# A change to a kernel

A Trainium2 kernel in raw Bass for eight cores. Each change is traced through the code before it is run; then its result is given, and at the end why.

## The inputs

From the reference program:

~~~python
kernel_name = 'mk_sandwich_d1_jaxref_1024_826f98'
def setup_inputs(seed: int = 0):
    np.random.seed(seed)
    _w = jnp.asarray
    def _L0_attn_setup():
        import math
        import jax, jax.numpy as jnp
        import numpy as np
        N_HEAD = 16
        STEP_DIM = 4
        def _make_mask(T):
            m = jnp.tril(jnp.ones((T, T), dtype=jnp.float32))
            cols = jnp.arange(T)
            keep_col = cols % STEP_DIM != STEP_DIM - 1
            return m * keep_col[None, :].astype(jnp.float32)
        key = jax.random.key(seed)
        ks = jax.random.split(key, 9)
        B, T, C = (2, 2048, 1024)
        s = 1.0 / math.sqrt(C)
        return {'x': jax.random.normal(ks[0], (B, T, C), dtype=jnp.float32), 'Wq': jax.random.normal(ks[1], (C, C), dtype=jnp.float32) * s, 'bq': jnp.zeros((C,), dtype=jnp.float32), 'Wk': jax.random.normal(ks[2], (C, C), dtype=jnp.float32) * s, 'bk': jnp.zeros((C,), dtype=jnp.float32), 'Wv': jax.random.normal(ks[3], (C, C), dtype=jnp.float32) * s, 'bv': jnp.zeros((C,), dtype=jnp.float32), 'Wp': jax.random.normal(ks[4], (C, C), dtype=jnp.float32) * s, 'bp': jnp.zeros((C,), dtype=jnp.float32)}
    _L0_attn_in = _L0_attn_setup()
    def _L0_ffn_setup():
        import jax, jax.numpy as jnp
        import numpy as np
        NUM_OPS, B, T, D = (8, 8, 512, 1024)
        key = jax.random.key(seed)
        k1, k2, k3, k4 = jax.random.split(key, 4)
        x = jax.random.normal(k1, (B, T, D), dtype=jnp.float32)
        W = jax.random.normal(k2, (NUM_OPS, D, D), dtype=jnp.float32) * 0.02
        b = jnp.zeros((NUM_OPS, D), dtype=jnp.float32)
        logits = 0.001 * jax.random.normal(k3, (NUM_OPS,), dtype=jnp.float32)
        u = jax.random.uniform(k4, (NUM_OPS,), dtype=jnp.float32, minval=1e-06, maxval=1.0 - 1e-06)
        return {'x': x, 'W': W, 'b': b, 'logits': logits, 'u': u}
    _L0_ffn_in = _L0_ffn_setup()
    _d = {
        "L0_attn_x": _L0_attn_in["x"],
        "L0_attn_Wq": _L0_attn_in["Wq"],
        "L0_attn_bq": _L0_attn_in["bq"],
        "L0_attn_Wk": _L0_attn_in["Wk"],
        "L0_attn_bk": _L0_attn_in["bk"],
        "L0_attn_Wv": _L0_attn_in["Wv"],
        "L0_attn_bv": _L0_attn_in["bv"],
        "L0_attn_Wp": _L0_attn_in["Wp"],
        "L0_attn_bp": _L0_attn_in["bp"],
        "L0_ffn_W": _L0_ffn_in["W"],
        "L0_ffn_b": _L0_ffn_in["b"],
        "L0_ffn_logits": _L0_ffn_in["logits"],
        "L0_ffn_u": _L0_ffn_in["u"],
    }
    _x0 = _d["L0_attn_x"]
    _d["L0_attn_x"] = jax.random.normal(jax.random.fold_in(jax.random.key(seed), 1), (4, 4096, 1024), dtype=_x0.dtype)
    del _x0
    return _d
~~~

## The kernel

This version passes the check below. Parts that the changes do not touch are left out, as marked.

~~~python
import numpy as np
import ml_dtypes
import concourse.bass as bass
import concourse.mybir as mybir
from concourse.bass_utils import run_bass_kernel_spmd
from concourse.bass_core_rust import IndirectOffsetOnAxis
F32 = mybir.dt.float32
BF16 = mybir.dt.bfloat16
I32 = mybir.dt.int32
AF = mybir.ActivationFunctionType
ALU = mybir.AluOpType
AX = mybir.AxisListType
B, T, C, H, D = 4, 4096, 1024, 16, 64
KT = 3072
TQ = 2048
NT = 4
# ... lines 17 to 20 left out
BAND = 86
N0 = [0, 84, 170, 256, 340, 426]
DIAG = [[0], [1], [2, 5], [3, 4]]
def host_masks(r):
    m = np.zeros((128, 6, BAND), dtype=np.float32)
    for j in range(6):
        key = 128 * j + np.arange(128)
        pos = 4 * (key // 3) + key % 3
# ... lines 29 to 58 stand in the diff
    return {"K": 1.32, "Q": 1.73, "V": 1.73, "N": 0.5, "C": 0.3, "O": 1.73, "F": 1.73}[u[0]]
# ... lines 60 to 84 left out
def post_units():
    o = [pairs([("O", s, eh) for eh in range(2)]) for s in range(16)]
    f = [pairs([("F", s, eh) for eh in range(2)]) for s in range(16)]
# ... lines 88 to 95 stand in the diff
    out = []
# ... lines 97 to 105 left out
    return sum(w for _, _, w, _ in STEPS[s][1]) / 512
# ... lines 107 to 115 left out
TILES = token_tiles()
# ... lines 117 to 125 left out
def job_us(kind, key):
# ... lines 127 to 129 left out
    if kind in ("qk", "pv"):
        s = key if kind == "qk" else key[0]
        return (0.431 if kind == "pv" and key[1] == 2 else 0.2155) * step_us(s)
# ... lines 133 to 154 stand in the diff
           ("wv", 0, 0): 45.0, ("wv", 0, 1): 50.0, ("wk", 1, 0): 57.0, ("wk", 1, 1): 64.0,
# ... lines 156 to 162 stand in the diff
        jobs[kind, key] = (engine, job_us(kind, key), LANDS.get(kind, LAG.get(engine, 0.0)) if engine == "sp" else LAG.get(engine, 0.0),
                           [a for a in after if a is not None])
# ... lines 165 to 172 left out
        what, row, _, _ = TILES[i]
# ... lines 174 to 193 left out
    for kind, part in stream:
        u, c0, c1 = part
        after = []
# ... lines 197 to 222 left out
        for v in part_units(u) if c1 == slots(u) else ():
# ... lines 224 to 250 left out
            elif v[0] == "F":
                s = v[1]
                job("dve", "fadd", v[1:], ("made", v), ("final", s - 1) if s else None)
                if v[2]:
                    job("dve", "fstat", s, ("fadd", v[1:]))
                    job("pool", "froot", s, ("fstat", s))
# ... lines 257 to 266 stand in the diff
    job("pool", "biasrow", 0, ("made", ("O", 3, 1)))
    job("pool", "biasrow", 1, ("bcol", 0), ("biasrow", 0))
    job("sp", "brow", 0, ("biasrow", 1))
    for s in range(4):
# ... lines 271 to 281 stand in the diff
            *((("evict", ("K", 2 * t, e)), ("evict", ("K", 2 * t + 1, e)), ("evict", ("Q", t, e))) if opens else ()))
        job("act", "exp", s, ("qk", s), ("exp", s - 1) if s else None, ("pv", (s - 4, 1)) if s >= 4 else None,
# ... lines 284 to 290 stand in the diff
            ("ones", 0) if opens and t == 3 else None,
            *[("evict", ("V", p[0] // 3, p[0] % 3, 0)) for p in parts if k == 0])
        if which[1:]:
# ... lines 294 to 316 stand in the diff
            jobs[kind, key][3].append((kind, before))
    return jobs, lead, fills, attention
URGENT = {"ycopy": 1.7, "evict": 1.9, "exp": -1.6, "mask": 10.3, "bound": 5.0, "cmax": 2.8, "croot": 8.8,
# ... lines 320 to 328 left out
def lay_out(jobs, lead, fills, attention):
    landed = {("token", i): x for i, x in LOADED.items()}
    landed.update({("weight", w): x for w, x in WEIGHTS.items()})
    free = {e: 0.0 for e in ("pe", "dve", "act", "pool", "sp")}
    queue = {e: [] for e in free}
    open_ = {e: {} for e in free}
    left, follow = {}, {}
    streams = [list(attention), lead + [x for f in fills for x in f]]
# ... lines 337 to 343 stand in the diff
    shape = [True]
    def settle(k):
        engine, _, _, after = jobs[k]
# ... lines 347 to 353 left out
        landed[k] = x
# ... lines 355 to 358 left out
    for k, (_, _, _, after) in jobs.items():
# ... lines 360 to 363 left out
    for k in list(jobs):
        if not left[k] and k not in landed:
# ... lines 366 to 371 stand in the diff
        t = tile[at[0]]
# ... lines 373 to 376 left out
    while total > len(landed) - len(LOADED) - len(WEIGHTS):
        best = None
        for e in open_:
            if e == "pe":
# ... lines 381 to 387 stand in the diff
                continue
            for k, x in open_[e].items():
                rank = (max(x, free[e]), x - URGENT.get(k[0], 0.0), e, k)
                if best is None or rank[:2] < best[:2]:
                    best = rank
        if best is None:
            raise ValueError("nothing can go on: " + str([s[a:a + 2] for s, a in zip(streams, at)]))
# ... lines 395 to 418 stand in the diff
    sp.append((-393.5, "consts", 1))
    sp.append((-389.5, "consts", 2))
    dve.append((-400.0, "fixed", 0))
# ... lines 422 to 440 stand in the diff
    pool.append((landed["made", ("V", 7, 2, 1)] + 0.5, "bf", 0))
    sp.append((landed["made", ("V", 7, 2, 1)] + 0.5, "biases", 0))
    return [sorted(q, key=lambda item: item[0]) for q in (pe, dve, act, pool, sp)]
PE_Q, DVE_Q, ACT_Q, POOL_Q, SP_Q = make_order()
def numbers(queue, *kinds):
    out = {}
    for _, kind, key in queue:
        if kind in kinds:
            out[key] = len(out) + 1
    return out
UNITS = [u for _, kind, part in PE_Q if kind == "unit" and part[1] == 0
         for u in (part[0][1:] if part[0][0] == "P" else part[:1])]
# ... lines 453 to 462 left out
NEGC_N = numbers(DVE_Q, "negc")
BOUND_N = {}
for _, _kind, _key in DVE_Q:
# ... lines 466 to 470 left out
def build_nc():
# ... lines 472 to 483 left out
    bf_d = nc.dram_tensor("bf", [8, C], F32, kind="ExternalInput").ap()
# ... lines 485 to 491 stand in the diff
# ... lines 492 to 509 left out
    def over(name, shape, dt, home, skip=0):
        return nc.alloc_sbuf_tensor_at(name, shape, dt, offset=place[home] + skip)
    Ksb = sb("Ksb", [128, 8, 8, 384], BF16)
    Vsb = sb("Vsb", [128, 24, 1040], BF16)
    QY = sb("QY", [128, NT, 8, 512], BF16)
    wkb = sb("wkb", [128, 8, C], BF16)
    wqb = sb("wqb", [128, 8, C], BF16)
    wvb = sb("wvb", [128, 8, C], BF16)
    Pr = sb("Pr", [128, 4, 2, 512], BF16)
    fmA = sb("fmA", [128, 8, 384], BF16)
    fmB = sb("fmB", [128, 8, 384], BF16)
    yev = [sb(f"yev{i}", [65, C], F32) for i in range(2)]
    zb = sb("zb", [64, C], F32)
    bvb = sb("bvb", [128, C], F32)
    ksq = sb("ksq", [128, 2048], BF16)
    mk = sb("mk_sb", [128, 6, BAND], BF16)
# ... lines 526 to 542 left out
    negc = sb("negc", [128, 32], F32)
    zr = sb("zr", [128, 2, 8], F32)
    zi = sb("zi", [128, 2, 8], F32)
# ... lines 546 to 554 left out
    wpb = over("wpb", [128, 8, C], BF16, "wqb")
    wfb = over("wfb", [128, 8, C], BF16, "wkb")
# ... lines 557 to 560 left out
    xr = [over(f"xr{i}", [128, C], F32, "fmA", 4096 * i) for i in range(3)] + [over("xr3", [128, C], F32, "ksq")]
    ln3 = over("ln3", [128, C], BF16, "bvb")
    ln3T = [over("ln3Ta", [128, 8, 128], BF16, "bvb", 2048), ln3Tb]
    brow = over("brow", [128, 2, C], BF16, "QY")
    bsel = over("bsel", [128, 128], BF16, "QY", 4096)
# ... lines 566 to 578 stand in the diff
# ... lines 579 to 613 left out
    s_negc = sem("s_negc")
    s_qk = sem("s_qk")
    s_exp = sem("s_exp")
    s_mask = sem("s_mask")
    s_pv = sem("s_pv")
    s_pvhalf = sem("s_pvhalf")
    s_pairhalf = sem("s_pairhalf")
    s_ycopy = sem("s_ycopy")
    s_ycopyb = sem("s_ycopyb")
# ... lines 623 to 628 stand in the diff
# ... lines 629 to 632 left out
    s_x1 = sem("s_x1")
# ... lines 634 to 636 left out
    s_ln3 = sem("s_ln3")
    s_turn = [sem(f"s_turn{i}") for i in range(2)]
# ... lines 639 to 647 left out
    s_ot = sem("s_ot")
    s_ft = sem("s_ft")
    s_tzbn = sem("s_tzbn")
    s_tzst = sem("s_tzst")
    s_tzlog = sem("s_tzlog")
# ... lines 653 to 658 left out
    s_tln = sem("s_tln")
# ... lines 660 to 662 left out
# ... lines 663 to 668 stand in the diff
            return (s_eva, EVA_N[u]) if u in EVA_N else (s_evd, EVD_N[u])
        if u[0] == "N":
            return s_norm, NORM_N[u]
        if u[0] == "C":
            return s_cmax, CMAX_N[u[1:]]
        return (s_zadd, ZADD_N[u[1:]]) if u[0] == "O" else (s_fadd, FADD_N[u[1:]])
    def fm_view(i):
        _, _, slot, col = TILES[i]
# ... lines 677 to 681 left out
    def tensor_engine():
        PE = nc.tensor
# ... lines 684 to 759 left out
        def unit(part):
# ... lines 761 to 780 left out
            else:
                _, n0, h = u
                a, b = (0, 8) if h == 2 else (4 * h, 4 * h + 4)
                PE.wait_ge(s_bnd, BOUND_N[n0, h] + (4 if h == 2 else 3))
                mm = PE.matmul(ps[:, a:b], cbf[:, 32:160], prodm[:, a:b], start=True, stop=True)
# ... lines 786 to 793 stand in the diff
            for c, n0, w, off in parts:
# ... lines 795 to 800 left out
        def qk_ready(t, e):
            for u in (("K", 2 * t), ("K", 2 * t + 1), ("Q", t)):
                for last in (e - 1, e):
                    ev_sem, ev_n = evicted((*u, last))
# ... lines 805 to 815 stand in the diff
                    PE.wait_ge(s_fixed, 4)
                if k > 0:
                    PE.wait_ge(s_ycopy, k)
                    PE.wait_ge(s_ycopyb, k)
            if masked(s):
                PE.wait_ge(s_mask, MASK_N[s])
            else:
# ... lines 823 to 830 stand in the diff
                pv_ready(s)
            for i, (c, n0, w, off) in enumerate(parts):
                stop = ends and i == len(parts) - 1
                if part == 2:
                    for hd in range(2):
# ... lines 836 to 842 stand in the diff
                    h = 2 * hp + hd
# ... lines 844 to 893 stand in the diff
        for _, kind, key in PE_Q:
# ... lines 895 to 898 left out
            elif kind == "qk":
# ... lines 900 to 907 stand in the diff
        V = nc.vector
# ... lines 909 to 987 left out
            V.tensor_scalar(out=cc[:, a:b], in0=pj[UNIT_N["C", n, which] % 2][:, a:b], scalar1=1e-12, scalar2=None,
                            op0=ALU.max).then_inc(s_cmax, 1)
# ... lines 990 to 995 left out
        def select():
# ... lines 997 to 1008 left out
            V.tensor_scalar(out=gsc[:, 18:19], in0=gsc[:, 17:18], scalar1=-1024.0, scalar2=8192.0,
                            op0=ALU.mult, op1=ALU.add).then_inc(s_sel, 1)
            V.tensor_scalar(out=gidx[:], in0=gsc[:, 17:18], scalar1=-1.0, scalar2=8.0,
                            op0=ALU.mult, op1=ALU.add).then_inc(s_sel, 1)
            V.wait_ge(s_sel, 6)
# ... lines 1014 to 1032 stand in the diff
            if u == ("O", 0, 0):
# ... lines 1034 to 1085 left out
        def final(s):
# ... lines 1087 to 1090 left out
            V.scalar_tensor_tensor(out=sml[:, s % 4, 1:2], in0=st[:, 12:13], scalar=st[:, 15:16],
                                   in1=sml[:, s % 4, 0:1], op0=ALU.mult, op1=ALU.add).then_inc(s_fin, 1)
        def finish(s):
            x = xr[s % 4]
            V.wait_ge(s_fin, 2 * s + 2)
# ... lines 1096 to 1109 stand in the diff
            V.scalar_tensor_tensor(out=x, in0=tail_ps[j], scalar=st[:, 15:16], in1=x,
                                   op0=ALU.mult, op1=ALU.add).then_inc(s_tx, 1)
            V.tensor_tensor(out=st[:, 48:49], in0=st[:, 12:13], in1=st[:, 15:16], op=ALU.mult).then_inc(s_tx, 1)
# ... lines 1113 to 1117 left out
            V.wait_ge(s_txst, 2 * j + 1)
# ... lines 1119 to 1132 stand in the diff
                V.scalar_tensor_tensor(out=half, in0=tail_ps[j][:, eh, :], scalar=tst[:, j, 47:48], in1=half,
                                       op0=ALU.mult, op1=ALU.add).then_inc(s_tfin, 1)
        for _, kind, key in DVE_Q:
# ... lines 1136 to 1195 left out
    def scalar_engine():
        A = nc.scalar
# ... lines 1198 to 1220 left out
        def croot(key):
# ... lines 1222 to 1225 left out
            A.activation(out=cc[:, a:b], in_=cc[:, a:b], func=AF.Exp, scale=0.5, bias=cst[:, 1:2]).then_inc(s_croot, 1)
# ... lines 1227 to 1253 stand in the diff
            A.wait_ge(s_txlog, j + 1)
            A.activation(out=st[:, 31:32], in_=st[:, 30:31], func=AF.Exp, scale=-0.5).then_inc(s_txroot, 1)
# ... lines 1256 to 1270 stand in the diff
            A.wait_ge(s_tflog, j + 1)
            A.activation(out=st[:, 47:48], in_=st[:, 46:47], func=AF.Exp, scale=-0.5).then_inc(s_tfroot, 1)
            A.wait_ge(s_tfroot, 3 * j + 1)
            A.activation(out=st[:, 51:52], in_=st[:, 44:45], func=AF.Identity, bias=st[:, 48:49],
                         scale=st[:, 47:48]).then_inc(s_tfroot, 1)
# ... lines 1276 to 1282 stand in the diff
                A.wait_ge(s_tfin, 2 * j + eh + 1)
                A.activation(out=half, in_=half, func=AF.Identity, bias=tst[:, j, 52:53],
                             scale=1.0).then_inc(s_tdone, 1)
        for _, kind, key in ACT_Q:
# ... lines 1287 to 1305 left out
            elif kind == "ycopyb":
                ycopyb(key)
# ... lines 1308 to 1322 stand in the diff
# ... lines 1323 to 1327 left out
    def pool_engine():
        G = nc.gpsimd
# ... lines 1330 to 1350 left out
        def x1root(s):
            G.wait_ge(s_xstat, s + 1)
            root(xst[:, s % 2, :], s_xroot)
        def froot(s):
# ... lines 1355 to 1368 stand in the diff
            G.dma_start(out=wpb[:, 4 * h:4 * h + 4, :],
# ... lines 1370 to 1385 left out
        for _, kind, key in POOL_Q:
# ... lines 1387 to 1407 left out
            elif kind == "wp":
                G.wait_ge(s_unit, UNIT_N["Q", 3, 7])
                load_rows(0)
                load_rows(1)
# ... lines 1412 to 1418 stand in the diff
            else:
                G.wait_ge(s_unit, UNIT_N["V", 7, 2, 1])
                G.indirect_dma_start(out=bfb[:], out_offset=None, in_=bf_d,
                                     in_offset=IndirectOffsetOnAxis(gidx[:, 0:1], 0)).then_inc(s_bf, 16)
    def sync_engine():
        S = nc.sync
# ... lines 1425 to 1446 left out
        for _, kind, key in SP_Q:
# ... lines 1448 to 1460 left out
# ... lines 1461 to 1476 stand in the diff
                S.wait_ge(s_bf, 16)
                S.dma_start(out=bcol[:, 1, :], in_=bfb[0:1, :]).then_inc(s_bcol, 16)
# ... lines 1479 to 1486 left out
            elif kind == "resid":
                if key == 0:
                    S.wait_ge(s_unit, UNIT_N["V", 7, 2, 1])
                if key >= 4:
# ... lines 1491 to 1516 stand in the diff
# ... lines 1517 to 1564 left out
~~~

## The check

Each version is built for the chip and then run in the instruction-level simulator with its race detector on. The run must end, and the outputs must be finite and agree with the reference within bounds. A version can fail by a data race, a semaphore race, a deadlock, NaN or inf, wrong values, a read of memory that it has not written, or a refusal by the build. The simulator fills memory that was never written with NaN and refuses most reads of bytes that still belong to an earlier tile.

## Change 1, to the kernel above

~~~diff
--- before.py
+++ after.py
@@ -29,30 +29,45 @@
         query = 2 * (N0[j] + np.arange(BAND)) + r
         m[:, j, :] = pos[:, None] <= query[None, :]
     return np.ascontiguousarray(m.reshape(128, 6 * BAND))
-def steps_of(t):
-    full = [[(c, 0, 512, 0)] for c in range(6 * t)]
-    diag = []
-    for js in DIAG:
-        off, parts = 0, []
-        for j in js:
-            parts.append((6 * t + j, N0[j], 512 - N0[j], off))
-            off += 512 - N0[j]
-        diag.append(parts)
-    return full + diag
+PASSES = [(t, hp, 0, 512) for t in range(NT) for hp in range(8)][:-1] + [
+    (3, 7, 0, 256), (3, 7, 256, 384), (3, 7, 384, 512)]
+def width(k):
+    return PASSES[k][3] - PASSES[k][2]
+def steps_of(t, q0, q1):
+    if q1 - q0 == 512:
+        blocks = [[c] for c in range(6 * t)] + [[6 * t + j for j in js] for js in DIAG]
+        first = [[(c, N0[c - 6 * t] if c >= 6 * t else 0) for c in cs] for cs in blocks]
+        blocks = [[(c, n0, 512 - n0) for c, n0 in cs] for cs in first]
+    else:
+        blocks = [[]]
+        for c in range(6 * t + 6):
+            n0 = max(q0, N0[c - 6 * t] if c >= 6 * t else 0)
+            if n0 < q1:
+                if sum(w for _, _, w in blocks[-1]) + q1 - n0 > 512:
+                    blocks.append([])
+                blocks[-1].append((c, n0, q1 - n0))
+    return [[(c, n0, w, sum(v for _, _, v in cs[:i])) for i, (c, n0, w) in enumerate(cs)] for cs in blocks]
 STEPS = []
 FIRST, LAST = [], []
-for _t in range(NT):
-    for _hp in range(8):
-        FIRST.append(len(STEPS) // 2)
-        STEPS += [(8 * _t + _hp, parts) for parts in steps_of(_t)]
-        LAST.append(len(STEPS) // 2 - 1)
-NP = len(STEPS) // 2
+for _k, (_t, _hp, _q0, _q1) in enumerate(PASSES):
+    FIRST.append(len(STEPS))
+    STEPS += [(_k, parts) for parts in steps_of(_t, _q0, _q1)]
+    LAST.append(len(STEPS) - 1)
+NS = len(STEPS)
 BASE = [FIRST[8 * t] for t in range(NT)]
-COUNT = [LAST[8 * t + 7] + 1 - FIRST[8 * t] for t in range(NT)]
-TAIL = [12, 13, 14, 15]
+TAIL = [14, 15]
+def bands(s):
+    k, parts = STEPS[s]
+    out = []
+    for c, n0, w, off in parts:
+        j = c - 6 * PASSES[k][0]
+        if j >= 0:
+            lo, hi = max(n0, N0[j]), min(n0 + w, N0[j] + BAND)
+            if lo < hi:
+                out.append((j, lo - N0[j], hi - N0[j], off + lo - n0))
+    return out
 def masked(s):
-    k, parts = STEPS[s]
-    return parts[0][0] >= 6 * (k // 8)
+    return bool(bands(s))
 def unit_us(u):
     if u[0] == "P":
         return 2 * unit_us(u[1])
@@ -88,8 +103,7 @@
     mid = o[0] + o[1]
     for s in range(2, 12):
         mid += o[s] + f[s - 2]
-    mid += f[10] + f[11]
-    return mid
+    return mid + f[10] + f[11] + o[12] + o[13] + f[12] + f[13]
 def part_units(u):
     return u[1:] if u[0] == "P" else (u,)
 def pieces(units):
@@ -133,22 +147,27 @@
     if kind == "exp":
         return 0.16 + 0.854 * step_us(key)
     if kind == "mask":
-        return 0.47 * len(STEPS[key][1])
+        return sum(0.2 + 0.0031 * (b - a) for _, a, b, _ in bands(key))
     if kind == "evict":
         return {"V": 0.61, "K": 0.5, "Q": 0.6}[key[0]]
     if kind == "square":
         return 0.88 if key[1] == "K" else 1.13
     if kind == "norm":
         return 0.48 if key[1] == "K" else 0.6
+    if kind in ("ycopy", "ycopyb", "ynorm"):
+        w = width(key[0] if kind == "ynorm" else key)
+        return {"ycopy": 0.61, "ycopyb": 0.5, "ynorm": 0.61}[kind] - 0.001 * (512 - w)
     return {"turnin": 0.45, "stats": 1.51, "apply": 0.74, "rstd": 0.92 if kind == "rstd" and key >= 10 else 0.6,
             "feature": 1.25 if kind == "feature" and key >= 10 else 0.93, "token": 0.4,
-            "bound": 0.8, "cmax": 0.16, "croot": 0.55, "negc": 0.2, "ycopy": 0.61, "ycopyb": 0.5, "zrow": 0.5, "zinv": 0.15,
-            "zout": 0.35, "zback": 0.5, "ynorm": 0.61, "zadd": 0.6, "zstat": 1.51, "zroot": 0.9, "x1": 1.27, "xstat": 1.51,
+            "bound": 0.8, "cmax": 0.16, "croot": 0.55, "negc": 0.2, "zrow": 0.5, "zinv": 0.15,
+            "zout": 0.35, "zback": 0.5, "zadd": 0.6, "zstat": 1.51, "zroot": 0.9, "x1": 1.27, "xstat": 1.51,
             "x1root": 0.9, "ln3": 0.74, "turn": 1.25, "fadd": 0.6, "fstat": 1.51, "froot": 0.9, "final": 1.34,
             "finish": 0.68, "store": 0.4, "resid": 0.4, "ones": 0.2, "load": 0.6, "wf": 1.0, "bcol": 0.9,
-            "biasrow": 2.0, "brow": 3.0}[kind]
+            "biasrow": 2.0, "brow": 3.0, "tailb": 3.5, "taile": 0.43, "tailf": 3.9, "tailz": 1.65, "tailzroot": 0.6,
+            "tailx": 3.3, "tailln": 2.3, "tailturn": 0.4, "tailfs": 1.65, "tailfroot": 1.2, "taillast": 1.55,
+            "tailout": 1.3, "tailstore": 0.6}[kind]
 LANDS = {"token": 9.0, "feature": 3.2, "zrow": 5.3, "zout": 1.5, "zback": 6.0, "turn": 2.3, "store": 2.3,
-         "resid": 6.2, "bcol": 3.0}
+         "resid": 6.2, "bcol": 3.0, "tailturn": 2.3, "tailstore": 2.3}
 LAG = {"pe": 0.37, "dve": 0.3, "act": 0.26, "pool": 0.17, "sp": 0.2}
 LOADED = {0: 7.2, 1: 8.7, 2: 12.4, 3: 15.8, 4: 18.4, 5: 20.6, 6: 28.0, 7: 31.0, 8: 34.0, 9: 37.0}
 WEIGHTS = {("wk", 0, 0): 14.0, ("wk", 0, 1): 22.0, ("wq", 0, 0): 31.0, ("wq", 0, 1): 40.0,
@@ -156,7 +175,8 @@
            ("wq", 1, 0): 69.0, ("wq", 1, 1): 74.0, ("wv", 1, 0): 79.0, ("wv", 1, 1): 84.0}
 LOADS = list(WEIGHTS)
 IN_TURN = ("token", "stats", "rstd", "apply", "feature", "ycopy", "ycopyb", "zrow", "zinv", "zout", "zback", "ynorm", "zstat",
-           "zroot", "x1", "xstat", "x1root", "ln3", "turn", "fstat", "froot", "final", "finish", "store", "resid")
+           "zroot", "x1", "xstat", "x1root", "ln3", "turn", "fstat", "froot", "final", "finish", "store", "resid", "tailz",
+           "tailzroot", "tailx", "tailln", "tailturn", "tailfs", "tailfroot", "taillast", "tailout", "tailstore")
 def jobs_of():
     jobs = {}
     def job(engine, kind, key, *after):
@@ -257,10 +277,11 @@
                     job("dve", "final", s, ("froot", s))
                     job("dve", "finish", s, ("final", s))
                     job("sp", "store", s, ("finish", s))
-                    job("sp", "resid", s + 4, ("store", s))
+                    if s < 12:
+                        job("sp", "resid", s + 4, ("store", s))
     for i in range(2, 12):
         job("pool", "load", i, ("weight", LOADS[i - 2]), ("load", i - 1) if i > 2 else None)
-    first = 2 * BASE[3]
+    first = BASE[3]
     for c in range(8):
         job("pool", "wf", c, ("made", ("K", 7, 7)), ("exp", first - 24 + 5 * c))
     job("sp", "bcol", 0, ("made", ("O", 3, 1)))
@@ -271,11 +292,11 @@
         job("sp", "resid", s, ("made", ("V", 7, 2, 1)))
     job("dve", "ones", 0, ("apply", 39))
     attention = []
-    for s in range(2 * NP):
+    for s in range(NS):
         k, parts = STEPS[s]
-        t, hp = k // 8, k % 8
-        new = s == 2 * FIRST[k]
-        opens = new and (hp == 0 or k == 4)
+        t, hp, q0, _ = PASSES[k]
+        new = s == FIRST[k]
+        opens = new and ((hp, q0) == (0, 0) or k == 4)
         half = hp // 4 if t == 0 else 2
         e = 3 if k == 0 else 7
         job("pe", "qk", s, ("exp", s - 2) if s >= 2 else None,
@@ -284,7 +305,7 @@
             ("negc", (t, half)) if opens else None)
         if masked(s):
             job("pool", "mask", s, ("exp", s), ("load", 5), ("mask", s - 1) if s and masked(s - 1) else None)
-        which = (0, 1) if s + 3 < 2 * NP else (2,)
+        which = (0, 1) if s + 3 < NS else (2,)
         job("pe", "pv", (s, which[0]), ("mask" if masked(s) else "exp", s), ("ycopy", k - 1) if new and k else None,
             ("ycopyb", k - 1) if new and k else None,
             ("evict", ("V", 2 * t + 1, 2, 1)) if opens and k else None,
@@ -294,23 +315,37 @@
             job("pe", "pv", (s, 1), ("pv", (s, 0)))
         if s < 3:
             attention.append(("qk", s))
-    for s in range(2 * NP):
-        if s + 3 < 2 * NP:
+    for s in range(NS):
+        if s + 3 < NS:
             attention += [("pv", (s, 0)), ("qk", s + 3), ("pv", (s, 1))]
         else:
             attention.append(("pv", (s, 2)))
-    for k in range(32):
-        last = 2 * LAST[k] + 1
-        summed = ("pv", (last, 1 if last + 3 < 2 * NP else 2))
+    for k in range(len(PASSES)):
+        last = LAST[k]
+        summed = ("pv", (last, 1 if last + 3 < NS else 2))
         job("dve", "ycopy", k, summed, ("ynorm", (k - 2, 1)) if k >= 2 else None)
         job("act", "ycopyb", k, summed, ("ynorm", (k - 2, 1)) if k >= 2 else None)
-        by = "sp" if k < 31 else "act"
+        by = "sp" if k < len(PASSES) - 1 else "act"
         job(by, "zrow", k, ("ycopy", k), ("ycopyb", k))
         job("dve", "zinv", k, ("zrow", k))
         job(by, "zout", k, ("zinv", k))
         job(by, "zback", k, ("zout", k), ("ynorm", (k - 1, 1)) if k else None)
         for hd in range(2):
             job("dve", "ynorm", (k, hd), ("zback", k))
+    for s in TAIL:
+        job("pe", "tailb", s, ("exp", NS - 16 + s), ("ynorm", (30, 1)), ("brow", 0))
+        job("pe", "taile", s, ("tailb", s), ("ynorm", (s + 18, 1)))
+        job("dve", "tailz", s, ("taile", s))
+        job("act", "tailzroot", s, ("tailz", s))
+        job("dve", "tailx", s, ("tailzroot", s), ("resid", s))
+        job("act", "tailln", s, ("tailx", s))
+        job("sp", "tailturn", s, ("tailln", s))
+        job("pe", "tailf", s, ("tailturn", s))
+        job("dve", "tailfs", s, ("tailf", s))
+        job("act", "tailfroot", s, ("tailfs", s))
+        job("dve", "taillast", s, ("tailfroot", s))
+        job("act", "tailout", s, ("taillast", s))
+        job("sp", "tailstore", s, ("tailout", s))
     for kind in IN_TURN:
         keys = sorted(key for name, key in jobs if name == kind)
         for before, key in zip(keys, keys[1:]):
@@ -337,7 +372,7 @@
     at = [0, 0]
     size = [len(f) for f in fills]
     gone = [len(lead) + sum(size[:t]) for t in range(5)]
-    tile = [STEPS[x[1] if x[0] == "qk" else x[1][0]][0] // 8 for x in attention]
+    tile = [PASSES[STEPS[x[1] if x[0] == "qk" else x[1][0]][0]][0] for x in attention]
     steps = [tile.count(t) for t in range(NT)]
     past = [sum(steps[:t]) for t in range(NT)]
     total = len(jobs)
@@ -366,6 +401,12 @@
             settle(k)
     def next_pe():
         heads = [streams[i][at[i]] if at[i] < len(streams[i]) else None for i in range(2)]
+        if heads[0] is None:
+            ends = [(max(x, free["pe"]), 2, k) for k, x in open_["pe"].items() if k[0][:4] == "tail"]
+            f = heads[1]
+            if f in open_["pe"]:
+                ends.append((max(open_["pe"][f], free["pe"]), 1, f))
+            return min(ends) if ends else None
         a, f = [None if h is None or h not in open_["pe"] else max(open_["pe"][h], free["pe"]) for h in heads]
         if a is None or f is None:
             return None if a is None and f is None else (f, 1) if a is None else (a, 0)
@@ -381,7 +422,7 @@
                 pick = next_pe()
                 if pick is None:
                     continue
-                rank = (pick[0], 0.0, e, streams[pick[1]][at[pick[1]]])
+                rank = (pick[0], 0.0, e, streams[pick[1]][at[pick[1]]] if pick[1] < 2 else pick[2])
                 if best is None or rank[:2] < best[:2]:
                     best = rank
                     which = pick[1]
@@ -395,24 +436,21 @@
         x, _, e, k = best
         _, us, lag, _ = jobs[k]
         if e == "pe":
-            wide = k[0] == "turnin" or k == ("pv", 2) or (k[0] == "unit" and k[1][0][0] != "P")
+            wide = (k[0] in ("turnin", "tailb", "taile", "tailf") or (k[0] == "pv" and k[1][1] == 2)
+                    or (k[0] == "unit" and k[1][0][0] != "P"))
             us += SWITCH * (wide != shape[0])
             shape[0] = wide
         del open_[e][k]
         queue[e].append((x, *k))
         free[e] = x + us
         land(k, x + us + lag)
-        if e == "pe":
+        if e == "pe" and which < 2:
             at[which] += 1
     return queue, landed
 def make_order():
     jobs, lead, fills, attention = jobs_of()
     queue, landed = lay_out(jobs, lead, fills, attention)
     pe, dve, act, pool, sp = [queue[e] for e in ("pe", "dve", "act", "pool", "sp")]
-    over = max(landed["pv", (2 * NP - 1, 2)], landed["finish", 11] - 13.0)
-    for i, s in enumerate(TAIL):
-        pe.append((over + 20.0 + 0.1 * i, "tailo", s))
-        pe.append((over + 30.0 + 0.1 * i, "tailf", s))
     sp.append((-400.0, "consts", 0))
     for i in range(10):
         sp.append((-399.0 + i, "token", i))
@@ -422,19 +460,6 @@
     act.append((-400.0, "warm", 0))
     act.append((LOADED[9] + 5.0, "gumbel", 0))
     dve.append((LOADED[9] + 14.0, "select", 0))
-    at = over + 13.5
-    z_at, x_at, f_at, last_at = [0.0, 1.4, 5.2, 9.0], [2.8, 6.6, 10.4, 12.8], [15.2, 18.6, 22.0, 26.0], [17.4, 21.0, 24.5, 28.3]
-    for j, s in enumerate(TAIL):
-        dve.append((at + z_at[j], "tailz", s))
-        act.append((at + z_at[j] + 1.4, "tailzroot", s))
-        dve.append((at + x_at[j], "tailx", s))
-        act.append((at + x_at[j] + 2.4, "tailln", s))
-        sp.append((at + x_at[j] + 4.5, "turn", s))
-        dve.append((at + f_at[j], "tailfs", s))
-        act.append((at + f_at[j] + 1.4, "tailfroot", s))
-        dve.append((at + last_at[j], "taillast", s))
-        act.append((at + last_at[j] + 0.6, "tailout", s))
-        sp.append((at + last_at[j] + 1.2, "tailstore", s))
     pool.append((-400.0, "load", 0))
     pool.append((-399.0, "load", 1))
     pool.append((landed["made", ("Q", 3, 7)] + 0.5, "wp", 0))
@@ -485,7 +510,7 @@
     lu_d = nc.dram_tensor("lu", [1, 16], F32, kind="ExternalInput").ap()
     mk_d = nc.dram_tensor("mk", [128, 6 * BAND], F32, kind="ExternalInput").ap()
     out_d = nc.dram_tensor("out", [TQ, C], F32, kind="ExternalOutput").ap()
-    zscr_d = nc.dram_tensor("zscr", [32, C], F32, kind="Internal").ap()
+    zscr_d = nc.dram_tensor("zscr", [len(PASSES), C], F32, kind="Internal").ap()
     part = np.arange(128)
     sel_c = np.zeros((128, 32), dtype=ml_dtypes.bfloat16)
     sel_c[0:64, 0:16] = 1.0
@@ -566,13 +591,14 @@
     tst = over("tst", [128, 4, 64], F32, "QY", 4608)
     bcol = over("bcol", [128, 2, 8], F32, "QY", 5632)
     bpart = over("bpart", [128, 3, 2, 8], BF16, "QY", 5696)
-    ln3t = [ln3, over("ln3t", [128, C], BF16, "wvb", 8192)]
+    ln3s = [over(f"ln3s{j}", [128, C], BF16, "QY", 8192 + 2048 * j) for j in range(2)]
+    ln3sT = [over(f"ln3sT{j}", [128, 8, 128], BF16, "QY", 12288 + 2048 * j) for j in range(2)]
     fm = [fmA, fmB, fmQ]
     sps = [nc.alloc_psum_tensor(f"sps{i}", [128, 2, 512], F32) for i in range(2)]
     yab = nc.alloc_psum_tensor("yab", [128, 1024], F32)
     pjs = nc.alloc_psum_tensor("pj", [128, 2, 512], F32)
     pj = [pjs[:, i, :] for i in range(2)]
-    tail_ps = [pjs[:], sps[0][:], sps[1][:], yab[:].rearrange("p (a f) -> p a f", a=2)]
+    tail_ps = [sps[(NS + j) % 2][:] for j in range(2)]
     def sem(name):
         return nc.alloc_semaphore(name=name)
     s_lead = [sem(f"s_lead{i}") for i in range(10)]
@@ -623,6 +649,7 @@
     s_zrow = [sem(f"s_zrow{i}") for i in range(2)]
     s_zinv = sem("s_zinv")
     s_zout = sem("s_zout")
+    s_zlast = sem("s_zlast")
     s_zback = sem("s_zback")
     s_ynorm = sem("s_ynorm")
     s_res = [sem(f"s_res{i}") for i in range(4)]
@@ -663,6 +690,7 @@
     s_tfroot = sem("s_tfroot")
     s_tfin = sem("s_tfin")
     s_tdone = sem("s_tdone")
+    s_tturn = [sem(f"s_tturn{j}") for j in range(2)]
     s_out = [sem(f"s_out{i}") for i in range(4)]
     def evicted(u):
         if u[0] in "KQV":
@@ -786,8 +814,8 @@
             mm.then_inc(s_unit, 1)
         def qk(s):
             k, parts = STEPS[s]
-            t, hp = k // 8, k % 8
-            if s == 2 * FIRST[k] and (hp == 0 or k == 4):
+            t, hp, _, _ = PASSES[k]
+            if s == FIRST[k] and (hp == 0 or k == 4):
                 qk_ready(t, 3 if k == 0 else 7)
             if s >= 2:
                 PE.wait_ge(s_exp, s - 1)
@@ -805,11 +833,11 @@
                     PE.wait_ge(ev_sem, ev_n)
         def pv_ready(s):
             k, parts = STEPS[s]
-            t, hp = k // 8, k % 8
+            t, hp, _, _ = PASSES[k]
             if k == 0:
                 for c, _, _, _ in parts:
                     PE.wait_ge(s_evd, EVD_N["V", c // 3, c % 3, 0])
-            if s == 2 * FIRST[k]:
+            if s == FIRST[k]:
                 if k == 4 or (k and hp == 0):
                     PE.wait_ge(s_evd, EVD_N["V", 2 * t + 1, 2, 1])
                 if t == 3 and hp == 0:
@@ -823,8 +851,8 @@
                 PE.wait_ge(s_exp, s + 1)
         def pv(s, part):
             k, parts = STEPS[s]
-            hp = k % 8
-            begins, ends = s == 2 * FIRST[k], s == 2 * LAST[k] + 1
+            hp = PASSES[k][1]
+            begins, ends = s == FIRST[k], s == LAST[k]
             if part == 1:
                 PE.wait_ge(s_pvhalf, s + 1)
             else:
@@ -836,7 +864,7 @@
                         h = 2 * hp + hd
                         mm = PE.matmul(yab[0:65, 512 * hd + n0:512 * hd + n0 + w],
                                        Vsb[:, c, 65 * h:65 * h + 65], Pr[:, s % 4, hd, off:off + w],
-                                       start=begins, stop=stop)
+                                       start=(begins and i == 0), stop=stop)
                     continue
                 for row in range(2):
                     hd = row ^ part ^ (s % 2)
@@ -844,50 +872,34 @@
                     mm = PE.matmul(yab[0:65, 512 * hd + n0:512 * hd + n0 + w],
                                    Vsb[64 * row:64 * row + 64, c, 65 * h:65 * h + 65],
                                    Pr[64 * row:64 * row + 64, s % 4, hd, off:off + w],
-                                   start=(begins and part == 0), stop=(stop and part == 1),
+                                   start=(begins and part == 0 and i == 0), stop=(stop and part == 1),
                                    tile_position=(64 * row, 0))
             mm.then_inc(s_pv if part > 0 else s_pvhalf, 1)
-        def tail_begin(s, eh):
-            bank = tail_ps[s - 12][:, eh, :]
-            PE.matmul(bank, bsel[:], brow[:, 0, 512 * eh:512 * eh + 512], start=True, stop=False)
-            for c in range(7):
-                PE.matmul(bank, QY[:, 3, c, 128 * (s - 12):128 * (s - 11)],
-                          wpb[:, c, 512 * eh:512 * eh + 512], start=False, stop=False)
-        def tail_end(s, eh):
-            PE.matmul(tail_ps[s - 12][:, eh, :], QY[:, 3, 7, 128 * (s - 12):128 * (s - 11)],
-                      wpb[:, 7, 512 * eh:512 * eh + 512], start=False, stop=True).then_inc(s_ot, 1)
-        def tail_o(s):
-            if s == 12:
+        def tail_begin(s):
+            j = s - 14
+            if s == 14:
                 PE.wait_ge(s_brow, 96)
                 PE.wait_ge(s_ynorm, 62)
-                for u in UNITS[-2:]:
-                    ev_sem, ev_n = evicted(u)
-                    PE.wait_ge(ev_sem, ev_n)
-            if s == 13:
-                PE.wait_ge(s_exp, 2 * NP - 1)
-            if s == 14:
-                PE.wait_ge(s_exp, 2 * NP)
-            if s == 15:
-                PE.wait_ge(s_ycopy, 32)
-                PE.wait_ge(s_ycopyb, 32)
-            tail_begin(s, 0)
-            if s < 15:
-                tail_begin(s, 1)
-            else:
-                PE.wait_ge(s_ynorm, 64)
-                for r in (12, 13, 14):
-                    tail_end(r, 0)
-                    tail_end(r, 1)
-                tail_end(15, 0)
-                tail_begin(15, 1)
-                tail_end(15, 1)
+            PE.wait_ge(s_exp, NS - 1 + j)
+            for eh in range(2):
+                bank = tail_ps[j][:, eh, :]
+                PE.matmul(bank, bsel[:], brow[:, 0, 512 * eh:512 * eh + 512], start=True, stop=False)
+                for c in range(7):
+                    PE.matmul(bank, QY[:, 3, c, 128 * (s - 12):128 * (s - 11)],
+                              wpb[:, c, 512 * eh:512 * eh + 512], start=False, stop=False)
+        def tail_end(s):
+            PE.wait_ge(s_ynorm, 2 * (s + 19))
+            for eh in range(2):
+                PE.matmul(tail_ps[s - 14][:, eh, :], QY[:, 3, 7, 128 * (s - 12):128 * (s - 11)],
+                          wpb[:, 7, 512 * eh:512 * eh + 512], start=False, stop=True).then_inc(s_ot, 1)
         def tail_f(s):
-            PE.wait_ge(s_turn[s % 2], 16 * (s // 2 + 1))
+            j = s - 14
+            PE.wait_ge(s_tturn[j], 16)
             for eh in range(2):
-                bank = tail_ps[s - 12][:, eh, :]
+                bank = tail_ps[j][:, eh, :]
                 PE.matmul(bank, bsel[:], brow[:, 1, 512 * eh:512 * eh + 512], start=True, stop=False)
                 for c in range(8):
-                    mm = PE.matmul(bank, ln3T[s % 2][:, c, :], wfb[:, c, 512 * eh:512 * eh + 512],
+                    mm = PE.matmul(bank, ln3sT[j][:, c, :], wfb[:, c, 512 * eh:512 * eh + 512],
                                    start=False, stop=(c == 7))
                 mm.then_inc(s_ft, 1)
         PE.wait_ge(s_cbf, 16)
@@ -900,8 +912,10 @@
                 qk(key)
             elif kind == "pv":
                 pv(*key)
-            elif kind == "tailo":
-                tail_o(key)
+            elif kind == "tailb":
+                tail_begin(key)
+            elif kind == "taile":
+                tail_end(key)
             else:
                 tail_f(key)
     def vector_engine():
@@ -1014,19 +1028,22 @@
             V.tensor_scalar(out=gcol[:], in0=cfs[:, 8:16], scalar1=gsc[:, 18:19], scalar2=None,
                             op0=ALU.add).then_inc(s_sel, 1)
         def ycopy(k):
-            V.wait_ge(s_pv, 2 * LAST[k] + 2)
+            _, _, q0, q1 = PASSES[k]
+            V.wait_ge(s_pv, LAST[k] + 1)
             if k >= 2:
                 V.wait_ge(s_ynorm, 2 * k - 2)
-            V.tensor_copy(out=yev[k % 2][:, 0:512], in_=yab[0:65, 0:512]).then_inc(s_ycopy, 1)
+            V.tensor_copy(out=yev[k % 2][:, 0:q1 - q0], in_=yab[0:65, q0:q1]).then_inc(s_ycopy, 1)
         def zinv(k):
             V.wait_ge(s_zrow[k % 2], 16 * (k // 2 + 1))
-            V.reciprocal(out=zi[:, k % 2, :], in_=zr[:, k % 2, :]).then_inc(s_zinv, 1)
+            n = width(k) // 64
+            V.reciprocal(out=zi[:, k % 2, 0:n], in_=zr[:, k % 2, 0:n]).then_inc(s_zinv, 1)
         def ynorm(key):
             k, hd = key
-            t, hp = k // 8, k % 8
+            t, hp, q0, q1 = PASSES[k]
+            a, b = (q1 - q0) * hd, (q1 - q0) * (hd + 1)
             V.wait_ge(s_zback, 16 * (k + 1))
-            V.tensor_tensor(out=QY[64 * hd:64 * hd + 64, t, hp, :], in0=yev[k % 2][0:64, 512 * hd:512 * hd + 512],
-                            in1=zb[:, 512 * hd:512 * hd + 512], op=ALU.mult).then_inc(s_ynorm, 1)
+            V.tensor_tensor(out=QY[64 * hd:64 * hd + 64, t, hp, q0:q1], in0=yev[k % 2][0:64, a:b],
+                            in1=zb[:, a:b], op=ALU.mult).then_inc(s_ynorm, 1)
         def zadd(key):
             s, eh = key
             u = ("O", s, eh)
@@ -1096,14 +1113,14 @@
             V.tensor_scalar(out=x[:], in0=x[:], scalar1=sml[:, s % 4, 1:2], scalar2=None,
                             op0=ALU.subtract).then_inc(s_done, 1)
         def tail_z(s):
-            j = s - 12
+            j = s - 14
             for eh in range(2):
                 V.wait_ge(s_ot, 2 * j + eh + 1)
                 V.bn_stats(out=tst[:, j, 6 * eh:6 * eh + 6], in_=tail_ps[j][:, eh, :]).then_inc(s_tzbn, 1)
             V.wait_ge(s_tzbn, 2 * j + 2)
             V.bn_aggr(out=tst[:, j, 12:14], in_=tst[:, j, 0:12]).then_inc(s_tzst, 1)
         def tail_x(s):
-            j = s - 12
+            j = s - 14
             x, st = xr[s % 4][:].rearrange("p (a f) -> p a f", a=2), tst[:, j, :]
             V.wait_ge(s_tzroot, j + 1)
             V.wait_ge(s_res[s % 4], 16 * (s // 4 + 1))
@@ -1119,14 +1136,14 @@
             V.tensor_scalar(out=st[:, 49:50], in0=st[:, 28:29], scalar1=-1.0, scalar2=None,
                             op0=ALU.mult).then_inc(s_txst, 1)
         def tail_fs(s):
-            j = s - 12
+            j = s - 14
             for eh in range(2):
                 V.wait_ge(s_ft, 2 * j + eh + 1)
                 V.bn_stats(out=tst[:, j, 32 + 6 * eh:38 + 6 * eh], in_=tail_ps[j][:, eh, :]).then_inc(s_tfbn, 1)
             V.wait_ge(s_tfbn, 2 * j + 2)
             V.bn_aggr(out=tst[:, j, 44:46], in_=tst[:, j, 32:44]).then_inc(s_tfst, 1)
         def tail_last(s):
-            j, x = s - 12, xr[s % 4]
+            j, x = s - 14, xr[s % 4]
             V.wait_ge(s_tfroot, 3 * j + 1)
             for eh in range(2):
                 half = x[:, 512 * eh:512 * eh + 512]
@@ -1227,27 +1244,30 @@
         def exp(s):
             k, parts = STEPS[s]
             wide = sum(w for _, _, w, _ in parts)
-            if s == 2 * FIRST[k] and (k % 8 == 0 or k == 4):
-                A.wait_ge(s_negc, NEGC_N[k // 8, k // 4 if k < 8 else 2])
+            t, hp, _, _ = PASSES[k]
+            if s == FIRST[k] and (hp == 0 or k == 4):
+                A.wait_ge(s_negc, NEGC_N[t, hp // 4 if t == 0 else 2])
             A.wait_ge(s_qk, s + 1)
             if s >= 4:
                 A.wait_ge(s_pv, s - 3)
             A.activation(out=Pr[:, s % 4, :, 0:wide], in_=sps[s % 2][:, :, 0:wide], func=AF.Exp,
-                         bias=negc[:, k:k + 1], scale=0.125).then_inc(s_exp, 1)
+                         bias=negc[:, 8 * t + hp:8 * t + hp + 1], scale=0.125).then_inc(s_exp, 1)
         def ycopyb(k):
-            A.wait_ge(s_pv, 2 * LAST[k] + 2)
+            _, _, q0, q1 = PASSES[k]
+            A.wait_ge(s_pv, LAST[k] + 1)
             if k >= 2:
                 A.wait_ge(s_ynorm, 2 * k - 2)
-            A.activation(out=yev[k % 2][:, 512:1024], in_=yab[0:65, 512:1024], func=AF.Copy).then_inc(s_ycopyb, 1)
+            A.activation(out=yev[k % 2][:, q1 - q0:2 * (q1 - q0)], in_=yab[0:65, 512 + q0:512 + q1],
+                         func=AF.Copy).then_inc(s_ycopyb, 1)
         def tail_zroot(s):
-            st = tst[:, s - 12, :]
-            A.wait_ge(s_tzst, s - 11)
+            st = tst[:, s - 14, :]
+            A.wait_ge(s_tzst, s - 13)
             A.activation(out=st[:, 14:15], in_=st[:, 13:14], func=AF.Ln, bias=cst[:, 0:1],
                          scale=1.0).then_inc(s_tzlog, 1)
-            A.wait_ge(s_tzlog, s - 11)
+            A.wait_ge(s_tzlog, s - 13)
             A.activation(out=st[:, 15:16], in_=st[:, 14:15], func=AF.Exp, scale=-0.5).then_inc(s_tzroot, 1)
         def tail_ln(s):
-            j, st = s - 12, tst[:, s - 12, :]
+            j, st = s - 14, tst[:, s - 14, :]
             A.wait_ge(s_txst, 2 * j + 2)
             A.activation(out=st[:, 30:31], in_=st[:, 29:30], func=AF.Ln, bias=cst[:, 0:1],
                          scale=1.0).then_inc(s_txlog, 1)
@@ -1256,15 +1276,11 @@
             A.wait_ge(s_txroot, 2 * j + 1)
             A.activation(out=st[:, 50:51], in_=st[:, 49:50], func=AF.Identity,
                          scale=st[:, 31:32]).then_inc(s_txroot, 1)
-            if s == 13:
-                A.wait_ge(s_x1, 23)
-            else:
-                A.wait_ge(s_turn[(s - 2) % 2 if s > 12 else 1], 16 * (6 if s == 12 else (s - 2) // 2 + 1))
             A.wait_ge(s_txroot, 2 * j + 2)
-            A.activation(out=ln3t[s % 2][:], in_=xr[s % 4][:], func=AF.Identity, bias=st[:, 50:51],
+            A.activation(out=ln3s[j][:], in_=xr[s % 4][:], func=AF.Identity, bias=st[:, 50:51],
                          scale=st[:, 31:32]).then_inc(s_tln, 1)
         def tail_froot(s):
-            j, st = s - 12, tst[:, s - 12, :]
+            j, st = s - 14, tst[:, s - 14, :]
             A.wait_ge(s_tfst, j + 1)
             A.activation(out=st[:, 46:47], in_=st[:, 45:46], func=AF.Ln, bias=cst[:, 0:1],
                          scale=1.0).then_inc(s_tflog, 1)
@@ -1276,7 +1292,7 @@
             A.wait_ge(s_tfroot, 3 * j + 2)
             A.activation(out=st[:, 52:53], in_=st[:, 51:52], func=AF.Identity, scale=-1.0).then_inc(s_tfroot, 1)
         def tail_out(s):
-            j, x = s - 12, xr[s % 4]
+            j, x = s - 14, xr[s % 4]
             A.wait_ge(s_tfroot, 3 * j + 3)
             for eh in range(2):
                 half = x[:, 512 * eh:512 * eh + 512]
@@ -1308,15 +1324,17 @@
             elif kind == "zrow":
                 A.wait_ge(s_ycopy, key + 1)
                 A.wait_ge(s_ycopyb, key + 1)
-                A.dma_start(out=zr[:, key % 2, :], in_=yev[key % 2][64:65, :]).then_inc(s_zrow[key % 2], 16)
+                A.dma_start(out=zr[:, key % 2, 0:width(key) // 64], in_=yev[key % 2][64:65, 0:2 * width(key)]
+                            ).then_inc(s_zrow[key % 2], 16)
             elif kind == "zout":
                 A.wait_ge(s_zinv, key + 1)
-                A.dma_start(out=zscr_d[key].rearrange("(p f) -> p f", p=128),
-                            in_=zi[:, key % 2, :]).then_inc(s_zout, 16)
+                A.dma_start(out=zscr_d[key, 0:2 * width(key)].rearrange("(p f) -> p f", p=128),
+                            in_=zi[:, key % 2, 0:width(key) // 64]).then_inc(s_zlast, 16)
             elif kind == "zback":
-                A.wait_ge(s_zout, 16 * (key + 1))
+                A.wait_ge(s_zlast, 16)
                 A.wait_ge(s_ynorm, 2 * key)
-                A.dma_start(out=zb[:], in_=zscr_d[key].partition_broadcast(64)).then_inc(s_zback, 16)
+                A.dma_start(out=zb[:, 0:2 * width(key)], in_=zscr_d[key, 0:2 * width(key)].partition_broadcast(64)
+                            ).then_inc(s_zback, 16)
             elif kind == "tailzroot":
                 tail_zroot(key)
             elif kind == "tailln":
@@ -1355,14 +1373,12 @@
             G.wait_ge(s_fstat, s + 1)
             root(fst[:, s % 2, :], s_froot)
         def mask(s):
-            k, parts = STEPS[s]
             if s == 0:
                 G.wait_ge(s_mk, 16)
             G.wait_ge(s_exp, s + 1)
-            for i, (c, _, _, off) in enumerate(parts):
-                j = c - 6 * (k // 8)
-                view = Pr[:, s % 4, :, off:off + BAND]
-                op = G.tensor_tensor(out=view, in0=view, in1=mk[:, j:j + 1, :].broadcast_to([128, 2, BAND]),
+            for j, a, b, off in bands(s):
+                view = Pr[:, s % 4, :, off:off + b - a]
+                op = G.tensor_tensor(out=view, in0=view, in1=mk[:, j:j + 1, a:b].broadcast_to([128, 2, b - a]),
                                      op=ALU.mult)
             op.then_inc(s_mask, 1)
         def load_rows(h):
@@ -1412,7 +1428,7 @@
             elif kind == "wf":
                 G.wait_ge(s_sel, 8)
                 G.wait_ge(s_unit, UNIT_N["K", 7, 7])
-                G.wait_ge(s_exp, 2 * BASE[3] - 23 + 5 * key)
+                G.wait_ge(s_exp, BASE[3] - 23 + 5 * key)
                 G.indirect_dma_start(out=wfb[:, key, :], out_offset=None, in_=wf_d,
                                      in_offset=IndirectOffsetOnAxis(gcol[:, key:key + 1], 0)
                                      ).then_inc(s_wf[key], 16)
@@ -1461,16 +1477,18 @@
             elif kind == "zrow":
                 S.wait_ge(s_ycopy, key + 1)
                 S.wait_ge(s_ycopyb, key + 1)
-                S.dma_start(out=zr[:, key % 2, :], in_=yev[key % 2][64:65, :]).then_inc(s_zrow[key % 2], 16)
+                S.dma_start(out=zr[:, key % 2, 0:width(key) // 64], in_=yev[key % 2][64:65, 0:2 * width(key)]
+                            ).then_inc(s_zrow[key % 2], 16)
             elif kind == "zout":
                 S.wait_ge(s_zinv, key + 1)
-                S.dma_start(out=zscr_d[key].rearrange("(p f) -> p f", p=128),
-                            in_=zi[:, key % 2, :]).then_inc(s_zout, 16)
+                S.dma_start(out=zscr_d[key, 0:2 * width(key)].rearrange("(p f) -> p f", p=128),
+                            in_=zi[:, key % 2, 0:width(key) // 64]).then_inc(s_zout, 16)
             elif kind == "zback":
                 S.wait_ge(s_zout, 16 * (key + 1))
                 if key > 0:
                     S.wait_ge(s_ynorm, 2 * key)
-                S.dma_start(out=zb[:], in_=zscr_d[key].partition_broadcast(64)).then_inc(s_zback, 16)
+                S.dma_start(out=zb[:, 0:2 * width(key)], in_=zscr_d[key, 0:2 * width(key)].partition_broadcast(64)
+                            ).then_inc(s_zback, 16)
             elif kind == "bcol":
                 S.wait_ge(s_unit, UNIT_N["O", 3, 1])
                 S.dma_start(out=bcol[:, 0, :], in_=bp_d[0].rearrange("(p f) -> p f", p=128)).then_inc(s_bcol, 16)
@@ -1491,26 +1509,23 @@
                     S.wait_ge(s_out[key % 4], 16 * (key // 4))
                 S.dma_start(out=xr[key % 4][:], in_=xq_d[128 * key:128 * key + 128, :]).then_inc(s_res[key % 4], 16)
             elif kind == "turn":
-                if key < 12:
-                    S.wait_ge(s_ln3, key + 1)
-                else:
-                    S.wait_ge(s_tln, key - 11)
-                if key >= 14:
-                    S.wait_ge(s_ft, 2 * (key - 13))
-                elif key >= 2:
+                S.wait_ge(s_ln3, key + 1)
+                if key >= 2:
                     S.wait_ge(s_unit, UNIT_N["F", key - 2, 1])
-                staged = ln3 if key < 12 else ln3t[key % 2]
-                S.dma_start(out=ln3T[key % 2][:], in_=staged[:], transpose=True).then_inc(s_turn[key % 2], 16)
+                S.dma_start(out=ln3T[key % 2][:], in_=ln3[:], transpose=True).then_inc(s_turn[key % 2], 16)
+            elif kind == "tailturn":
+                S.wait_ge(s_tln, key - 13)
+                S.dma_start(out=ln3sT[key - 14][:], in_=ln3s[key - 14][:], transpose=True).then_inc(s_tturn[key - 14], 16)
             elif kind == "tailstore":
                 for eh in range(2):
-                    S.wait_ge(s_tdone, 2 * (key - 12) + eh + 1)
+                    S.wait_ge(s_tdone, 2 * (key - 14) + eh + 1)
                     S.dma_start(out=out_d[128 * key:128 * key + 128, 512 * eh:512 * eh + 512],
                                 in_=xr[key % 4][:, 512 * eh:512 * eh + 512]).then_inc(s_out[key % 4], 16)
             else:
                 S.wait_ge(s_done, key + 1)
                 S.dma_start(out=out_d[128 * key:128 * key + 128, :], in_=xr[key % 4][:]).then_inc(s_out[key % 4], 16)
         for i in range(4):
-            S.wait_ge(s_out[i], 80)
+            S.wait_ge(s_out[i], 64 if i < 2 else 80)
     tensor_engine()
     vector_engine()
     scalar_engine()
~~~

### Trace

1. The hunks, in order.
 - `PASSES`, `steps_of`, `bands`: 34 passes replace 32. The last (t=3, hp=7) pass is split at columns 256 and 384.
 - `TAIL`, `post_units`: O/F slots 12 and 13 move into the ordinary units.
 - `job_us`, `IN_TURN`, `jobs_of`, `lay_out`: the tail becomes scheduled jobs, and `resid` stops at 15.
 - `zscr`, `ln3s`, `ln3sT`, `tail_ps`: new homes in QY bytes 8192 to 16384; PSUM `sps`.
 - `s_zlast`, `s_tturn`: new semaphores.
 - `qk`, `pv`, tail PE code: pass indices, `start` flags, waits.
 - `ycopy`, `zinv`, `ynorm`, `ycopyb`, ACT/SP `zrow`, `zout`, `zback`: partial widths; `exp`: pass indices.
 - `mask`, `wf`, `turn`, `tailturn`, `tailstore`, final `s_out` waits.

2. Step counts. Full passes have 4, 10, 16 and 22 steps for t=0..3, so 31 passes give 416-22 = 394.
 - Pass 31 (0..256): c0..17 give nine steps of two. c18 (256) + c19 (172) = 428, and c20 (86) would make 514, so it opens another. 11 steps.
 - Pass 32: c0..19 at 128 make five steps; c20, c21, c22 (44) make the sixth.
 - Pass 33: five steps, then c20, c21, c22, c23 (86) = 470.
 NS = 417. No step exceeds one 512-column bank.

3. Are any masks lost? In pass 31, c18, c19, c20 give full 86-wide bands. In pass 32, c20 has lo 256, hi 256: none. c21 gives 256..342, and c22 gives 340..384, mask columns 0..44. In pass 33, c22 gives 384..426, mask columns 44..86, and c23 its full band. Each band is covered exactly once. Chunk c21 is absent from pass 31, where 256 is not below 256. `off + lo - n0` points at the right Pr column. A masked step makes `pv` wait on `s_mask`, numbered by Pool order, and `mask` itself waits `s_exp, s + 1`.

4. Does `start` clear a sum? The Trainium skill on PSUM says a first matmul clears the bits of the whole bank on its quadrants. The first step of pass 31 has two parts on the same columns 0..256; `begins and part == 0 and i == 0` starts each `yab` bank once, because rows 0 and 1 go to different `hd`. Part 1 and i=1 then accumulate. The first part covers all the pass's columns (256, 128, 128), so later narrower parts only add. Passes 32 and 33 begin at steps 405 and 411, both odd: `hd = row ^ part ^ (s % 2)` simply has row 0 start bank 1. Part 0 of s+1 has the same row-to-bank assignment as part 1 of s, so the alternation of row tiles is unaffected. Steps 414..416 use part 2 with full rows.

5. Does writing Y early damage Q, which shares QY? `ynorm` of pass 31 writes `QY[.., 3, 7, 0:256]`, while passes 32 and 33 read Q columns 256..512. `ynorm` 32 writes 256..384, while pass 33 reads 384..512. Disjoint. Head 7 of pass 31 has finished its qk by the time `s_pv` reaches LAST+1.

6. Packed yev and z. For width w, `ycopy` fills 0:w and `ycopyb` w:2w, from `yab` q0:q1 and 512+q0:512+q1. `zrow` moves 2w values into 128 x w/64: 512 = 128*4 and 256 = 128*2. `zinv`, `zout` and `zback` use the same counts, and `ynorm` takes `w*hd`. No element is read beyond what was written.

7. Semaphores shared by two DMA issuers. Pass 33 goes to ACT.
 - `s_zrow[1]`: the ACT increment follows `ycopy(33)`, which waits `s_ynorm` 64, hence after `zinv(31)` has consumed 256. Ordered.
 - `s_zout`: SP's wait for 16*33 could have met an ACT increment, but pass 33 uses `s_zlast`, incremented once.
 - `s_zback`: ACT waits `s_ynorm` 66 first, so pass 32's 528 was already consumed, and `zb` is free as well.
 zi[1] is rewritten by `zinv(33)` after `s_zback` 512, which followed `zout(31)`.

8. Tail PSUM. `tail_ps[0]` = sps[417%2] = sps[1], last used by step 415; its wait is `s_exp` 416. `tail_ps[1]` = sps[0], step 416, wait 417. Both close the exp read. `tail_begin` needs heads 0..6, passes 24..30: `s_ynorm` 62. `tail_end(14)` waits 66 (passes 0..32) and `tail_end(15)` waits 68. `tail_f` overwrites the bank after `s_tturn[j]`, which follows `s_tln`, which follows `s_txst`, behind the DVE read.

9. Counters assume 14 before 15, yet `tailb`, `taile`, `tailf` are not in `IN_TURN`. Can PE reverse them? Their inputs (exp 415/416, ynorm 32/33, tailturn 14/15) open in that order, and `min(ends)` breaks equal times by key, so 14 goes first; `s_ot` and `s_ft` count as read. The other tail kinds are chained.

10. The new `ln3s`/`ln3sT` homes lie in QY tile 1 (8192 bytes per tile; 16384 is its end). Could a QY tile 1 read still be open? Its last readers are the O units 4..7 on PE. The ACT write follows `s_txst`, `s_tzroot`, `s_tzst`, `s_ot`, the last being PE completions after those units, and matmuls complete in program order per the Trainium skill on TensorE. The transpose follows `s_tln`. The two printed transposing users, `turn` and `tailturn`, are on SP, one stream. Other tenants of that region are declared in lines left out; the printed ones end at byte 5792.

11. O slots 12, 13: their QY wait is in left-out lines. Pass 31's completion is count 64, which is also 16*(12//4+1), the tile-end count of the old numbering, so a generic wait still fits. F turns 12 and 13 wait `s_ln3` and `UNIT_N["F", key - 2, 1]`. They use `pj`, no longer shared with the tail. Residuals 4..15 follow stores 0..11; resid 14 waits `s_out[2]` 48. Final values: 4*16 = 64 for slots 0, 1; 48 + 32 = 80 for 2, 3. Exact.

12. `wf`: BASE[3] = 240 in steps, job exp 216+5c, wait 217+5c: consistent. `negc` index 8*t+hp stays under 32. Names dropped (`NP`, `COUNT`) do not show in printed lines; the left-out lines cannot be judged.

13. Does the schedule deadlock? Queues follow one topological layout, and the printed tail waits (brow, ynorm, exp, resid, turn) each have a matching job edge. Tail jobs are picked only once the attention stream is empty, together with the fill head, so neither starves the other.

14. No fault follows from the printed lines. The riskiest access is the tail's reuse of `sps` and of QY tile 1, closed by `PE.wait_ge(s_exp, NS - 1 + j)` and the `s_ot` chain. The remaining risk sits in the left-out lines, chiefly the wait of O units 12 and 13. The forecast is a pass.

Verdict before the run: it passes the check (chance of passing: 80 in 100).

### Result

The version passed the check.

## Why change 1 passed

A near version failed with a semaphore race:

~~~text
SemaphoreRace: Activation (I-11094) increments semaphore 179:s_zout from 528 to 544 and is not ordered after SP (I-12373)'s wait for it >= 528, which can be met by SP (I-12372) (incremented it to 528) and also by this update: on hardware the wait may pass after either.
~~~

From that version to this one:

~~~diff
--- before.py
+++ after.py
@@ -650,4 +650,5 @@
     s_zinv = sem("s_zinv")
     s_zout = sem("s_zout")
+    s_zlast = sem("s_zlast")
     s_zback = sem("s_zback")
     s_ynorm = sem("s_ynorm")
@@ -1329,7 +1330,7 @@
                 A.wait_ge(s_zinv, key + 1)
                 A.dma_start(out=zscr_d[key, 0:2 * width(key)].rearrange("(p f) -> p f", p=128),
-                            in_=zi[:, key % 2, 0:width(key) // 64]).then_inc(s_zout, 16)
+                            in_=zi[:, key % 2, 0:width(key) // 64]).then_inc(s_zlast, 16)
             elif kind == "zback":
-                A.wait_ge(s_zout, 16 * (key + 1))
+                A.wait_ge(s_zlast, 16)
                 A.wait_ge(s_ynorm, 2 * key)
                 A.dma_start(out=zb[:, 0:2 * width(key)], in_=zscr_d[key, 0:2 * width(key)].partition_broadcast(64)
~~~

Pass 33's normalising DMAs move to Activation (`by = "sp" if k < len(PASSES) - 1 else "act"`), while SP still serves passes 0 to 32. SP's `zback` of pass 32 waits `S.wait_ge(s_zout, 16 * (key + 1))`, which is 528. In the near version Activation's `zout` of pass 33 raised that same `s_zout` from 528 to 544.

Activation's increment waits only for `s_zinv` 34. That chain runs through `ycopy(33)`, whose `s_ynorm` wait is 64, pass 31 only. Nothing there orders it after SP's wait for pass 32, or after the increment to 528 that this wait counts. The message names exactly this pair and the values 528 and 544; the rule, a wait that a second unordered increment can also meet, comes from the message.

`.then_inc(s_zlast, 16)` with `A.wait_ge(s_zlast, 16)` gives Activation's DMA a semaphore of its own.

`s_zback` stays shared safely: Activation first waits `s_ynorm` 66, so DVE has already passed the 528 wait. `s_zrow[1]` is covered by the `s_ynorm` 64 wait.

The kernel before the change also had one pass, 31, that Activation served on the shared `s_zout`, and it passed. Likely the DVE queue put `ynorm` of pass 30 ahead of the work for that full 22-step pass; the new last pass has 6 steps. That queue order is not printed. The near version on a chip: not run.

The trace in hindsight. Step 7 decided it: it saw that SP's wait for `16*33` "could have met an ACT increment", which is the near version's message, and that `s_zlast` removes it. Recounted: 394 + 11 + 6 + 6 = 417 steps, `s_zout` wait 528, `s_zback` waits 512 and 528, `s_ynorm` waits 64 and 66. Step 14 ranked the tail's memory reuse as riskiest, while the near run broke at step 7's place. Steps 10, 11 and 12 leaned on left-out lines (other tenants of QY, the wait of the O units 12 and 13, dropped names), and step 9 took the order 14 before 15 from expected times. The pass settles these for the simulator only.

To carry over. When the last pass of a chain is issued from another engine, or is shortened, check for each shared semaphore that the new engine's increment is ordered after the other engine's last wait on it, or after the increments which that wait counted, by a printed wait.
